# A change to a kernel

A Trainium2 kernel in Tile for eight cores. Each change is traced through the code before it is run; then its result is given, and at the end why.

## The reference

~~~python
import numpy as np
import jax
import jax.numpy as jnp
def _softmax(x, axis=-1):
    return jax.nn.softmax(x, axis=axis)
def _gelu(x):
    return jax.nn.gelu(x, approximate=True)
def _silu(x):
    return jax.nn.silu(x)
def _sigmoid(x):
    return jax.nn.sigmoid(x)
def _layernorm(x, axis=-1, eps=1e-05):
    m = jnp.mean(x, axis=axis, keepdims=True)
    v = jnp.var(x, axis=axis, keepdims=True)
    return (x - m) / jnp.sqrt(v + eps)
def _scatter_add(tgt, idx, src, axis=0):
    return tgt.at[idx].add(src)
def _segment_sum(src, seg, n):
    return jax.ops.segment_sum(src, seg, n)
kernel_name = 'mk_sandwich_d1_jaxref_r8_4f4f7a'
def setup_float32(seed: int=0):
    np.random.seed(seed)
    _w = jnp.asarray
    def _L0_attn_setup():
        import jax, jax.numpy as jnp
        import numpy as np
        B, S, D = (4, 128, 128)
        H, M = (16, 64)
        HD = D // H
        key = jax.random.key(0)
        ks = jax.random.split(key, 8)
        return {'query': jax.random.normal(ks[0], (B, S, D), dtype=jnp.float32), 'w_qkv': jax.random.normal(ks[1], (3 * D, D), dtype=jnp.float32) * D ** (-0.5), 'b_qkv': jax.random.normal(ks[2], (3 * D,), dtype=jnp.float32) * 0.02, 'w_out': jax.random.normal(ks[3], (D, D), dtype=jnp.float32) * D ** (-0.5), 'b_out': jax.random.normal(ks[4], (D,), dtype=jnp.float32) * 0.02, 'freq_q': jax.random.normal(ks[5], (H, M, HD), dtype=jnp.float32), 'freq_k': jax.random.normal(ks[6], (H, M, HD), dtype=jnp.float32), 'freq_v': jax.random.normal(ks[7], (H, M, HD), dtype=jnp.float32)}
    _L0_attn_in = _L0_attn_setup()
    def _L0_ffn_setup():
        import jax, jax.numpy as jnp
        import numpy as np
        B, S, H, F, E, K = (2, 128, 128, 256, 8, 2)
        key = jax.random.key(0)
        ks = jax.random.split(key, 5)
        scale_h = 1.0 / np.sqrt(H)
        scale_f = 1.0 / np.sqrt(F)
        return {'inputs': jax.random.normal(ks[0], (B, S, H), dtype=jnp.float32), 'router_w': jax.random.normal(ks[1], (H, E), dtype=jnp.float32) * scale_h, 'w1': jax.random.normal(ks[2], (E, H, F), dtype=jnp.float32) * scale_h, 'w3': jax.random.normal(ks[3], (E, H, F), dtype=jnp.float32) * scale_h, 'w2': jax.random.normal(ks[4], (E, F, H), dtype=jnp.float32) * scale_f}
    _L0_ffn_in = _L0_ffn_setup()
    _d = {'L0_attn_query': _L0_attn_in['query'], 'L0_attn_w_qkv': _L0_attn_in['w_qkv'], 'L0_attn_b_qkv': _L0_attn_in['b_qkv'], 'L0_attn_w_out': _L0_attn_in['w_out'], 'L0_attn_b_out': _L0_attn_in['b_out'], 'L0_attn_freq_q': _L0_attn_in['freq_q'], 'L0_attn_freq_k': _L0_attn_in['freq_k'], 'L0_attn_freq_v': _L0_attn_in['freq_v'], 'L0_ffn_router_w': _L0_ffn_in['router_w'], 'L0_ffn_w1': _L0_ffn_in['w1'], 'L0_ffn_w3': _L0_ffn_in['w3'], 'L0_ffn_w2': _L0_ffn_in['w2']}
    _x0 = _d['L0_attn_query']
    _d['L0_attn_query'] = jax.random.normal(jax.random.fold_in(jax.random.key(0), 1), (8, 512, 128), dtype=_x0.dtype)
    del _x0
    return _d
def reference_float32(L0_attn_query, L0_attn_w_qkv, L0_attn_b_qkv, L0_attn_w_out, L0_attn_b_out, L0_attn_freq_q, L0_attn_freq_k, L0_attn_freq_v, L0_ffn_router_w, L0_ffn_w1, L0_ffn_w3, L0_ffn_w2):
    def _L0_attn_ref(query, w_qkv, b_qkv, w_out, b_out, freq_q, freq_k, freq_v):
        import jax, jax.numpy as jnp
        import numpy as np
        B, S, D = (4, 128, 128)
        H, M = (16, 64)
        HD = D // H
        b, s, d = query.shape
        h, m, hd = freq_q.shape
        fft_base = jnp.fft.fft(jnp.eye(s, dtype=jnp.float32)).astype(jnp.complex64)
        qkv = query @ w_qkv.T + b_qkv
        q, k, v = jnp.split(qkv, 3, axis=-1)
        def heads(x):
            return x.reshape(b, s, h, hd).transpose(0, 2, 1, 3)
        q, k, v = (heads(q), heads(k), heads(v))
        def to_freq(x):
            xc = x.astype(jnp.complex64)
            return jnp.einsum('bhsd,fs->bhfd', xc, jnp.conj(fft_base))
        def filt(xf, w):
            xt = xf[:, :, :m] * w.astype(jnp.complex64)[None]
            return jnp.pad(xt, ((0, 0), (0, 0), (0, s - m), (0, 0)))
        q_fft = filt(to_freq(q), freq_q)
        k_fft = filt(to_freq(k), freq_k)
        v_fft = filt(to_freq(v), freq_v)
        scores = jnp.sum(jnp.real(q_fft * jnp.conj(k_fft)), axis=-1, keepdims=True)
        attn = jax.nn.softmax(scores, axis=2)
        out_fft = attn.astype(jnp.complex64) * v_fft
        out = jnp.real(jnp.einsum('bhfd,fs->bhsd', out_fft, fft_base))
        out = out.transpose(0, 2, 1, 3).reshape(b, s, d)
        return out @ w_out.T + b_out
    def _L0_ffn_ref(inputs, router_w, w1, w3, w2):
        import jax, jax.numpy as jnp
        import numpy as np
        B, S, H, F, E, K = (2, 128, 128, 256, 8, 2)
        b, s, h = inputs.shape
        x = inputs.reshape(-1, h)
        logits = x @ router_w
        top_vals, top_idx = jax.lax.top_k(logits, K)
        importance = jax.nn.softmax(top_vals.astype(jnp.float32), axis=-1).astype(x.dtype)
        one_hot = top_idx[..., None] == jnp.arange(E)[None, None, :]
        combine = jnp.sum(jnp.where(one_hot, importance[..., None], 0.0), axis=1)
        gate = jax.nn.silu(jnp.einsum('th,ehf->etf', x, w1))
        up = jnp.einsum('th,ehf->etf', x, w3)
        expert_out = jnp.einsum('etf,efh->eth', gate * up, w2)
        out = jnp.einsum('te,eth->th', combine, expert_out)
        return out.reshape(b, s, h)
    x = L0_attn_query
    x = x + _layernorm(_L0_attn_ref(_layernorm(x, axis=-1), L0_attn_w_qkv, L0_attn_b_qkv, L0_attn_w_out, L0_attn_b_out, L0_attn_freq_q, L0_attn_freq_k, L0_attn_freq_v), axis=-1)
    x = x + _layernorm(_L0_ffn_ref(_layernorm(x, axis=-1), L0_ffn_router_w, L0_ffn_w1, L0_ffn_w3, L0_ffn_w2), axis=-1)
    return x
_drawn_inputs = setup_float32
def setup_float32(seed=0):
    import zlib
    import numpy as np
    out = dict(_drawn_inputs(seed))
    spreads = {}
    factors = {'L0_attn_b_out': 3.857}
    for name, (base, spread) in spreads.items():
        noise = np.random.default_rng([zlib.crc32(name.encode()), seed]).standard_normal(out[name].shape)
        drawn = base * np.exp(spread * noise) if base else spread * noise
        out[name] = jnp.asarray(drawn.astype(out[name].dtype))
    for name, factor in factors.items():
        out[name] = (out[name] * factor).astype(out[name].dtype)
    return out
def setup_inputs():
    return {k: jnp.asarray(v).astype(jnp.bfloat16) for k, v in setup_float32(0).items()}
def reference(**inputs):
    out = reference_float32(**{k: v.astype(jnp.float32) for k, v in inputs.items()})
    return jax.tree.map(lambda v: v.astype(jnp.bfloat16), out)
~~~

## The kernel

This version passes the check below.

~~~python
from contextlib import ExitStack
import numpy as np
import ml_dtypes
from concourse import mybir
from concourse.libnrt import (
    PhysicalAddress,
    get_dma_mask_from_physical,
    logical_to_physical_core_id,
)
F32 = mybir.dt.float32
BF16 = mybir.dt.bfloat16
ALU = mybir.AluOpType
ACTF = mybir.ActivationFunctionType
AX = mybir.AxisListType
POOL = mybir.EngineType.Pool
SP = mybir.EngineType.SP
S, D, H, M, HD, E, FF = 512, 128, 16, 64, 8, 8, 256
EPS = 1e-5
def input_shard_spec():
    return {"L0_attn_query": (("core_a", "core_b", "hbm"), None, None)}
def _constants():
    t = np.arange(S)
    f = np.arange(M)
    ang = 2.0 * np.pi * ((t[:, None] * f[None, :]) % S) / S
    dft = np.concatenate([np.cos(ang), np.sin(ang)], axis=1)
    dft_p = dft.reshape(128, 4, 128)
    inv = np.ascontiguousarray(dft_p.transpose(2, 1, 0)).reshape(128, 512)
    blk = (np.arange(128)[:, None] // HD == np.arange(128)[None, :] // HD).astype(np.float32)
    c16 = np.concatenate([np.eye(128), np.eye(128) - 1.0 / 128], axis=1).astype(ml_dtypes.bfloat16)
    return (dft_p.reshape(128, 512).astype(np.float32), blk, inv.astype(np.float32),
            inv.astype(ml_dtypes.bfloat16), c16)
def kernel(tc, ins, outs):
    nc = tc.nc
    V, A, P, PE, SY = nc.vector, nc.scalar, nc.gpsimd, nc.tensor, nc.sync
    x_d = ins["L0_attn_query"]
    out_d = outs[0]
    np_dft, np_blk, np_d32, np_d16, np_c16 = _constants()
    dft_d = nc.inline_tensor(np_dft, name="k_dft")
    blk_d = nc.inline_tensor(np_blk, name="k_blk")
    d32_d = nc.inline_tensor(np_d32, name="k_d32")
    d16_d = nc.inline_tensor(np_d16, name="k_d16")
    c16_d = nc.inline_tensor(np_c16, name="k_c16")
    with (
        tc.sbuf_pool(name="sb", bufs=1) as sb,
        tc.sbuf_pool(name="work", bufs=4) as wk,
        tc.psum_pool(name="ps", bufs=1) as ps,
    ):
        _n = [0]
        def T(shape, dt=F32, name=None):
            _n[0] += 1
            return sb.tile(list(shape), dt, name=name or f"t{_n[0]}")
        def PS(tag):
            _n[0] += 1
            return ps.tile([128, 512], F32, name=f"p{_n[0]}", tag=tag, bufs=2)
        recv = T([128, 8, 4, 128], BF16, "recv")
        with tc.manual_schedule(), ExitStack() as stack:
            _body(tc, nc, ins, x_d, out_d, dft_d, blk_d, d32_d, d16_d, c16_d, T, PS, wk, recv, stack)
def _body(tc, nc, ins, x_d, out_d, dft_d, blk_d, d32_d, d16_d, c16_d, T, PS, wk, recv, stack):
    V, A, P, PE, SY = nc.vector, nc.scalar, nc.gpsimd, nc.tensor, nc.sync
    x = T([128, 4, 128], BF16, "x")
    SY.dma_start(out=x[:], in_=x_d[0].rearrange("(p c) d -> p c d", c=4))
    c16 = T([128, 256], BF16, "c16")
    SY.dma_start(out=c16[:], in_=c16_d[:, :])
    wq = T([128, 3, 128], BF16, "wq")
    SY.dma_start(out=wq[:], in_=ins["L0_attn_w_qkv"][:, :].rearrange("(j o) d -> o j d", j=3))
    dft = T([128, 4, 128], F32, "dft")
    SY.dma_start(out=dft[:], in_=dft_d[:, :].rearrange("p (c f) -> p c f", c=4))
    frv = T([128, 128], BF16, "frv")
    P.memset(frv[64:128], 0.0)
    combs = [T([128, 144], BF16, f"comb{h}") for h in range(2)]
    for h in range(2):
        P.memset(combs[h][:], 0.0)
    bq = T([128, 384], BF16, "bq")
    P.memset(bq[:], 0.0)
    fr = T([128, 128], BF16, "fr")
    P.dma_start(out=fr[0:64].rearrange("m (h d) -> m h d", h=H), in_=ins["L0_attn_freq_q"][:, :, :].rearrange("h m d -> m h d"))
    P.dma_start(out=fr[64:128].rearrange("m (h d) -> m h d", h=H), in_=ins["L0_attn_freq_k"][:, :, :].rearrange("h m d -> m h d"))
    P.dma_start(out=frv[0:64].rearrange("m (h d) -> m h d", h=H), in_=ins["L0_attn_freq_v"][:, :, :].rearrange("h m d -> m h d"))
    SY.dma_start(out=bq[0:1, :], in_=ins["L0_attn_b_qkv"][:].rearrange("(a p) -> a p", a=1))
    blk = T([128, 128], F32, "blk")
    SY.dma_start(out=blk[:], in_=blk_d[:, :])
    w1 = T([128, E, FF], BF16, "w1")
    w3 = T([128, E, FF], BF16, "w3")
    w2 = T([128, E, 2, 128], BF16, "w2")
    def load_w2(h):
        SY.dma_start(out=w2[:, 4 * h:4 * h + 4], in_=ins["L0_ffn_w2"][4 * h:4 * h + 4, :, :].rearrange("e (p g) h -> p e g h", g=2))
    load_w2(0)
    wo = T([128, 128], BF16, "wo")
    SY.dma_start(out=wo[:], in_=ins["L0_attn_w_out"][:, :])
    rw = T([128, 8], BF16, "rw")
    SY.dma_start(out=rw[:], in_=ins["L0_ffn_router_w"][:, :])
    bo = T([128, 128], BF16, "bo")
    V.memset(bo[:], 0.0)
    SY.dma_start(out=bo[:, 0:1], in_=ins["L0_attn_b_out"][:].rearrange("(p a) -> p a", a=1))
    load_w2(1)
    d16 = T([128, 4, 128], BF16, "d16")
    SY.dma_start(out=d16[:], in_=d16_d[:, :].rearrange("p (c f) -> p c f", c=4))
    d32 = T([128, 4, 128], F32, "d32")
    SY.dma_start(out=d32[:], in_=d32_d[:, :].rearrange("p (c f) -> p c f", c=4))
    SY.dma_start(out=w1[:], in_=ins["L0_ffn_w1"][:, :, :].rearrange("e h f -> h e f"))
    SY.dma_start(out=w3[:], in_=ins["L0_ffn_w3"][:, :, :].rearrange("e h f -> h e f"))
    ident, center = c16[:, 0:128], c16[:, 128:256]
    A.preload_act_table(ACTF.Abs_reciprocal_sqrt)
    wz = T([128, 512], BF16, "wz")
    V.memset(wz[:], 0.0)
    epst = T([128, 1], F32, "epst")
    V.memset(epst[:], EPS)
    mhalf = T([128, 4], F32, "mhalf")
    V.memset(mhalf[:], -0.5)
    prod = T([128, 2, 65], F32, "prod")
    V.memset(prod[:], 0.0)
    e512 = T([128, 128], BF16, "e512")
    V.memset(e512[:], 0.0)
    V.memset(e512[0:1, 0:1], 512.0)
    def warm(n, cols=512, tag="c"):
        t = PS(tag)
        for _ in range(n):
            PE.matmul(t[:, 0:cols], wz[:, 0:128], wz[:, 0:cols], start=True, stop=True)
    warm(7)
    junk = T([128, 4, 128], BF16, "junk")
    stat = T([128, 4, 2], F32, "stat")
    mean, var1 = stat[:, :, 0], stat[:, :, 1]
    bst = T([128, 3, 6], F32, "bst")
    q3 = T([128, 1], F32, "q3")
    nm3 = T([128, 1], F32, "nm3")
    A.activation(junk[:, 3], x[:, 3], ACTF.Identity, scale=1.0 / 128, accum_out=mean[:, 3:4])
    A.activation(junk[:, 3], x[:, 3], ACTF.Square, scale=128.0 ** -0.5, accum_out=q3[:])
    for c in range(3):
        V.bn_stats(bst[:, c], x[:, c])
    V.scalar_tensor_tensor(nm3[:], mean[:, 3:4], -1.0, mean[:, 3:4], ALU.mult, ALU.mult)
    for c in range(3):
        V.bn_aggr(stat[:, c], bst[:, c])
    V.tensor_tensor(var1[:, 3:4], q3[:], nm3[:], ALU.add)
    r1 = T([128, 4], F32, "r1")
    A.activation(r1[:], var1, ACTF.Abs_reciprocal_sqrt, bias=epst[:])
    A.preload_act_table(ACTF.Exp)
    xh = T([128, 4, 128], F32, "xh")
    for c, eng in ((0, V), (3, P), (1, V), (2, V)):
        eng.tensor_scalar(xh[:, c], x[:, c], mean[:, c:c + 1], r1[:, c:c + 1], ALU.subtract, ALU.mult)
    xc = T([128, 4, 128], F32, "xc")
    P.tensor_tensor(xc[:], x[:], mean.unsqueeze(2).to_broadcast([128, 4, 128]), ALU.subtract)
    hident = T([128, 128], BF16, "hident")
    P.tensor_scalar(hident[:], ident, 0.5, None, ALU.mult)
    wt_ps = PS("g")
    for j in (1, 0, 2):
        PE.matmul(wt_ps[:, j * 128:(j + 1) * 128], wq[:, j], ident, start=True, stop=True)
    xf_ps = PS("u")
    for c in range(4):
        PE.matmul(xf_ps[:, 0:128], xh[:, c], dft[:, c], start=(c == 0), stop=(c == 3))
    wt = T([128, 384], F32, "wt")
    for j in (1, 0, 2):
        A.copy(wt[:, j * 128:(j + 1) * 128], wt_ps[:, j * 128:(j + 1) * 128])
    xf = T([128, 128], F32, "xf")
    V.tensor_copy(xf[:], xf_ps[:, 0:128])
    w2s = T([128, 16], F32, "w2s")
    w2mf = T([128, 16], F32, "w2mf")
    w2c = T([128, E, 2, 128], BF16, "w2c")
    w2f = w2[:].rearrange("p e g h -> p (e g) h")
    w2cf = w2c[:].rearrange("p e g h -> p (e g) h")
    w2h = T([128, 8, 64], F32, "w2h")
    w2q = T([128, 8, 32], F32, "w2q")
    w2o = T([128, 16, 16], F32, "w2o")
    def w2fold(a):
        P.tensor_tensor(w2h[:], w2f[:, a:a + 8, 0:64], w2f[:, a:a + 8, 64:128], ALU.add)
        P.tensor_tensor(w2q[:], w2h[:, :, 0:32], w2h[:, :, 32:64], ALU.add)
        P.tensor_tensor(w2o[:, a:a + 8], w2q[:, :, 0:16], w2q[:, :, 16:32], ALU.add)
    def w2sum(a):
        V.reduce_sum(w2s[:, a:a + 8], w2o[:, a:a + 8], axis=AX.X)
    def w2mean(a):
        V.tensor_scalar(w2mf[:, a:a + 8], w2s[:, a:a + 8], -1.0 / 128, None, ALU.mult)
    def w2sub(a, b):
        P.tensor_tensor(w2cf[:, a:b], w2f[:, a:b], w2mf[:, a:b].unsqueeze(2).to_broadcast([128, b - a, 128]), ALU.add)
    def bias(j, tag):
        t = PS(tag)
        PE.matmul(t[:, 0:128], bq[:, j * 128:(j + 1) * 128], e512[:], start=True, stop=False)
        return t
    def project(j, t):
        PE.matmul(t[:, 0:128], wt[:, j * 128:(j + 1) * 128], xf[:], start=False, stop=True)
        return t[:, 0:128].rearrange("p (r f) -> p r f", r=2)
    w2fold(0)
    w2fold(8)
    xt_ps = PS("y")
    for c in range(4):
        PE.matmul(xt_ps[:, c * 128:(c + 1) * 128], x[:, c], ident, start=True, stop=True)
    xt = T([128, 512], BF16, "xt")
    A.copy(xt[:], xt_ps[:])
    f_ps = PS("g")
    PE.matmul(f_ps[:, 0:128], fr[:], ident, start=True, stop=True)
    kb, qb, vb = bias(1, "u"), bias(0, "g"), bias(2, "c")
    ft = T([128, 192], F32, "ft")
    V.tensor_copy(ft[:, 0:128], f_ps[:, 0:128])
    gqk = T([128, 64], F32, "gqk")
    V.tensor_tensor(gqk[:], ft[:, 0:64], ft[:, 64:128], ALU.mult)
    k_ps = project(1, kb)
    q_ps = project(0, qb)
    v_ps = project(2, vb)
    kg = T([128, 2, 64], F32, "kg")
    V.tensor_tensor(kg[:], k_ps, gqk[:].unsqueeze(1).to_broadcast([128, 2, 64]), ALU.mult)
    rwc_ps = PS("y")
    PE.matmul(rwc_ps[:, 0:8], center, rw[:], start=True, stop=True)
    V.tensor_tensor(prod[:, :, 0:64], q_ps, kg[:], ALU.mult)
    rwc_hi = T([128, 8], BF16, "rwc_hi")
    V.tensor_copy(rwc_hi[:], rwc_ps[:, 0:8])
    rwc_lo = T([128, 8], BF16, "rwc_lo")
    V.tensor_tensor(rwc_lo[:], rwc_ps[:, 0:8], rwc_hi[:], ALU.subtract)
    wo_ps = PS("c")
    PE.matmul(wo_ps[:, 0:128], wo[:], center, start=True, stop=True)
    PE.matmul(wo_ps[:, 144:272], bo[:], center, start=True, stop=True)
    woc = T([128, 128], BF16, "woc")
    boc = T([128, 128], F32, "boc")
    A.copy(woc[:], wo_ps[:, 0:128])
    A.copy(boc[:], wo_ps[:, 144:272])
    PE.matmul(f_ps[:, 128:192], frv[:], ident[:, 0:64], start=True, stop=True)
    sc_ps = PS("u")
    PE.matmul(sc_ps[:, 0:65], blk[:], prod[:, 0], start=True, stop=False)
    PE.matmul(sc_ps[:, 0:65], blk[:], prod[:, 1], start=False, stop=True)
    PE.matmul(wo_ps[:, 128:136], wo[:], rwc_hi[:], start=True, stop=False)
    PE.matmul(wo_ps[:, 128:136], wo[:], rwc_lo[:], start=False, stop=True)
    PE.matmul(wo_ps[:, 272:280], bo[:], rwc_hi[:], start=True, stop=False)
    PE.matmul(wo_ps[:, 272:280], bo[:], rwc_lo[:], start=False, stop=True)
    V.tensor_copy(ft[:, 128:192], f_ps[:, 128:192])
    nmx = T([128, 1], F32, "nmx")
    V.reduce_max(nmx[:], sc_ps[:, 0:65], axis=AX.X, negate=True)
    ex = T([128, 65], F32, "ex")
    den0 = T([128, 1], F32, "den0")
    A.activation(ex[:], sc_ps[:, 0:65], ACTF.Exp, bias=nmx[:], accum_out=den0[:])
    xz_ps = PS("y")
    for c in range(4):
        PE.matmul(xz_ps[:, c * 8:c * 8 + 8], xt[:, c * 128:(c + 1) * 128], rwc_hi[:], start=True, stop=False)
        PE.matmul(xz_ps[:, c * 8:c * 8 + 8], xt[:, c * 128:(c + 1) * 128], rwc_lo[:], start=False, stop=True)
    warm(20, 128, "y")
    we = T([128, 8], F32, "we")
    V.tensor_copy(we[:], wo_ps[:, 128:136])
    bext = T([128, 8], F32, "bext")
    V.tensor_copy(bext[:], wo_ps[:, 272:280])
    vf = T([128, 2, 64], F32, "vf")
    V.tensor_tensor(vf[:], v_ps, ft[:, 128:192].unsqueeze(1).to_broadcast([128, 2, 64]), ALU.mult)
    den = T([128, 1], F32, "den")
    V.scalar_tensor_tensor(den[:], ex[:, 64:65], float(S - M - 1), den0[:], ALU.mult, ALU.add)
    xz = T([128, 4, 8], F32, "xz")
    V.tensor_copy(xz[:].rearrange("p c e -> p (c e)"), xz_ps[:, 0:32])
    rden = T([128, 1], F32, "rden")
    V.reciprocal(rden[:], den[:])
    o16 = T([128, 2, 64], BF16, "o16")
    o32 = T([128, 2, 64], F32, "o32")
    exb = ex[:, 0:64].unsqueeze(1).to_broadcast([128, 2, 64])
    V.scalar_tensor_tensor(o16[:], exb, rden[:], vf[:], ALU.mult, ALU.mult)
    V.scalar_tensor_tensor(o32[:], exb, rden[:], vf[:], ALU.mult, ALU.mult)
    A.preload_act_table(ACTF.Abs_reciprocal_sqrt)
    ow_ps = PS("u")
    PE.matmul(ow_ps[:, 0:128], o16[:].rearrange("p r f -> p (r f)"), woc[:], start=True, stop=True)
    oe_ps = PS("u")
    PE.matmul(oe_ps[:, 0:8], o32[:].rearrange("p r f -> p (r f)"), we[:], start=True, stop=True)
    w2sum(0)
    ow = T([128, 128], BF16, "ow")
    V.tensor_tensor(ow[:], ow_ps[:, 0:128], boc[:], ALU.add)
    a_ps = [PS("y"), PS("y")]
    for c in range(4):
        PE.matmul(a_ps[c % 2][:, (c // 2) * 128:(c // 2) * 128 + 128], d16[:, c], ow[:], start=True, stop=True)
    w2mean(0)
    w2sub(0, 4)
    w2sub(4, 8)
    oe = T([128, 8], F32, "oe")
    V.tensor_tensor(oe[:], oe_ps[:, 0:8], bext[:], ALU.add)
    az_ps = [PS("u"), PS("u")]
    for c in range(4):
        PE.matmul(az_ps[c // 2][:, (c % 2) * 8:(c % 2) * 8 + 8], d32[:, c], oe[:], start=True, stop=True)
    def a_c(c):
        return a_ps[c % 2][:, (c // 2) * 128:(c // 2) * 128 + 128]
    cc = stack.enter_context(tc.collective(replica_groups=[list(range(8))], shared_outs=[recv[:]], sems=2))
    vp1 = T([128, 4], F32, "vp1")
    V.tensor_scalar(vp1[:], var1, 1.0 + EPS, None, ALU.add)
    qa = T([128, 4], F32, "qa")
    sxa = T([128, 4], F32, "sxa")
    ra = T([128, 4], F32, "ra")
    r2 = T([128, 4], F32, "r2")
    junk2 = T([128, 4, 128], BF16, "junk2")
    hA, hB = slice(0, 2), slice(2, 4)
    t1, t2, v2 = T([128, 4]), T([128, 4]), T([128, 4])
    z, z2, mx, dd, dr, sel, th = (T([128, 4, 8]) for _ in range(7))
    sm = T([128, 4])
    x1c = T([128, 4, 128], BF16, "x1c")
    dg = T([128, 4, 128], BF16, "dg")
    xT = T([128, 512], BF16, "xT")
    def sq(c):
        A.activation(junk[:, c], a_c(c), ACTF.Square, accum_out=qa[:, c:c + 1])
    def sx(c):
        V.scalar_tensor_tensor(junk2[:, c], a_c(c), 1.0 / 64, x[:, c], ALU.mult, ALU.mult, accum_out=sxa[:, c:c + 1])
    def var2(h, k):
        if k == 0:
            V.scalar_tensor_tensor(t1[:, h], ra[:, h], -EPS, sxa[:, h], ALU.mult, ALU.add)
        elif k == 1:
            V.tensor_tensor(t2[:, h], t1[:, h], ra[:, h], ALU.mult)
        else:
            V.tensor_tensor(v2[:, h], t2[:, h], vp1[:, h], ALU.add)
    def residual(c):
        V.scalar_tensor_tensor(x1c[:, c], a_c(c), ra[:, c:c + 1], xc[:, c], ALU.mult, ALU.add)
    def diag(c):
        V.tensor_scalar(dg[:, c], ident, r2[:, c:c + 1], None, ALU.mult)
    def transpose(cs, tag):
        t = PS(tag)
        for i, c in enumerate(cs):
            PE.matmul(t[:, i * 128:(i + 1) * 128], x1c[:, c], dg[:, c], start=True, stop=True)
        return t
    def zed(h, k):
        if k == 0:
            V.tensor_tensor(z[:, h], az_ps[h.start // 2][:, 0:16].rearrange("p (c e) -> p c e", c=2),
                            ra[:, h].unsqueeze(2).to_broadcast([128, 2, 8]), ALU.mult)
        else:
            V.tensor_tensor(z2[:, h], z[:, h], xz[:, h], ALU.add)
    def top2(h):
        for c in range(h.start, h.stop):
            V.max(mx[:, c], z2[:, c])
    def spans(h, k=None):
        if k in (None, 0):
            V.tensor_tensor(sm[:, h], mx[:, h, 0], mx[:, h, 1], ALU.add)
            V.tensor_tensor(sel[:, h], z2[:, h], mx[:, h, 1:2].to_broadcast([128, 2, 8]), ALU.is_ge)
        if k in (None, 1):
            V.scalar_tensor_tensor(dd[:, h], z2[:, h], 2.0, sm[:, h].unsqueeze(2).to_broadcast([128, 2, 8]), ALU.mult, ALU.subtract)
    def scaled(h):
        V.tensor_tensor(dr[:, h], dd[:, h], r2[:, h].unsqueeze(2).to_broadcast([128, 2, 8]), ALU.mult)
    def tanh(h):
        A.activation(th[:, h], dr[:, h], ACTF.Tanh, scale=0.5)
    def combine(h):
        V.scalar_tensor_tensor(combs[h.start // 2][:, 0:16].rearrange("p (c e) -> p c e", c=2), th[:, h], 1.0, sel[:, h], ALU.add, ALU.mult)
    qe = T([128, 2], F32, "qe")
    sq(0)
    sq(1)
    sx(0)
    sx(1)
    A.activation(ra[:, hA], qa[:, hA], ACTF.Abs_reciprocal_sqrt, bias=epst[:], scale=1.0 / 128)
    sq(2)
    sq(3)
    P.tensor_scalar(qe[:], qa[:, hB], 1.0 / 128, EPS, ALU.mult, ALU.add)
    P.tensor_tensor(ra[:, hB], qe[:], mhalf[:, 0:2], ALU.pow)
    var2(hA, 0)
    zed(hA, 0)
    for c in range(2):
        A.activation(r2[:, c:c + 1], ra[:, c:c + 1], ACTF.Abs_reciprocal_sqrt, bias=vp1[:, c:c + 1], scale=t1[:, c:c + 1])
    A.preload_act_table(ACTF.Silu)
    residual(0)
    zed(hA, 1)
    residual(1)
    top2(hA)
    diag(0)
    diag(1)
    warm(12, 256)
    xtA = transpose((0, 1), "g")
    spans(hA)
    sx(2)
    scaled(hA)
    tanh(hA)
    w2sum(8)
    V.tensor_copy(xT[:, 0:256], xtA[:, 0:256])
    w2mean(8)
    w2sub(8, 12)
    sx(3)
    combine(hA)
    ar = T([128, 2, 128], F32, "ar")
    for c in (2, 3):
        A.activation(ar[:, c - 2], a_c(c), ACTF.Identity, scale=ra[:, c:c + 1])
    zed(hB, 0)
    var2(hB, 0)
    var2(hB, 1)
    zed(hB, 1)
    var2(hB, 2)
    P.tensor_tensor(r2[:, hB], v2[:, hB], mhalf[:, 0:2], ALU.pow)
    P.tensor_tensor(x1c[:, hB], ar[:], xc[:, hB], ALU.add)
    top2(hB)
    xs = T([128, E, 512], BF16, "xs")
    sgs, hhs, cbps = {}, {}, {}
    y_ps = {}
    gps = {}
    def silu(i):
        sgs[i] = wk.tile([128, 512], BF16, name=f"sg{i}", tag="sg", bufs=12)
        A.activation(sgs[i][:], gps.pop(i)[:], ACTF.Silu)
    def G(i, silu_now=True, tag="g"):
        hf, e = divmod(i, E)
        g_ps = PS(tag)
        for f2 in range(2):
            PE.matmul(g_ps[:, f2 * 256:f2 * 256 + 256], w1[:, e, f2::2], xT[:, hf * 256:hf * 256 + 256], start=True, stop=True)
        gps[i] = g_ps
        if silu_now:
            silu(i)
    def CB(e, t, k=0):
        for c in range(2):
            PE.matmul(t[:, k * 256 + c * 128:k * 256 + c * 128 + 128],
                      combs[0][:, c * 8 + e:c * 8 + e + 1].to_broadcast([128, 128]), hident[:], start=True, stop=True)
    cbd = T([128, E, 512], BF16, "cbd")
    def spread(hf, e0):
        cols = slice(hf * 256, hf * 256 + 256)
        t = PS("c")
        for c in range(2):
            PE.matmul(t[:, c * 128:c * 128 + 128],
                      combs[hf][:, c * 8:c * 8 + 128], hident[:], start=True, stop=True)
        ct = T([128, 256], BF16, f"combT{hf}")
        A.copy(ct[:], t[:, 0:256])
        for e in range(e0, 8):
            SY.dma_start(out=cbd[:, e, cols], in_=ct[e:e + 1, :].unsqueeze(1).to_broadcast([1, 128, 256]))
    def xs_direct(e, t):
        V.tensor_tensor(xs[:, e, 0:256], t[:, 0:256], xT[:, 0:256], ALU.mult)
    def XS(p):
        hf, q = divmod(p, 4)
        cols = slice(hf * 256, hf * 256 + 256)
        if p in cbps:
            cbs = wk.tile([128, 512], BF16, name=f"cbs{p}", tag="cbs", bufs=3)
            A.copy(cbs[:], cbps[p][:])
            src = cbs[:].rearrange("p (e t) -> p e t", e=2)
        else:
            src = cbd[:, 2 * q:2 * q + 2, cols]
        P.tensor_tensor(xs[:, 2 * q:2 * q + 2, cols], src,
                        xT[:, cols].unsqueeze(1).to_broadcast([128, 2, 256]), ALU.mult)
    def U(i):
        hf, e = divmod(i, E)
        u_ps = PS("u")
        for f2 in range(2):
            PE.matmul(u_ps[:, f2 * 256:f2 * 256 + 256], w3[:, e, f2::2], xs[:, e, hf * 256:hf * 256 + 256], start=True, stop=True)
        hhs[i] = wk.tile([128, 512], BF16, name=f"hh{i}", tag="hh", bufs=6)
        sg, hh = sgs.pop(i), hhs[i]
        if i == 15:
            for c in range(2):
                h3, u3, g3 = (t[:].rearrange("p (f t) -> p f t", f=2)[:, :, c * 128:c * 128 + 128] for t in (hh, u_ps, sg))
                V.tensor_tensor(h3, u3, g3, ALU.mult)
        else:
            V.tensor_tensor(hh[:], u_ps[:], sg[:], ALU.mult)
    def W(i, cs=(0, 1)):
        hf, e = divmod(i, E)
        if e == 0:
            y = PS("y")
            if hf == 0:
                PE.matmul(y[:, 0:256], wz[:, 0:128], wz[:, 0:256], start=True, stop=False)
                y_ps[hf] = [y[:, 0:128], y[:, 128:256]]
            else:
                y_ps[hf] = [y[:, 0:128], PS("c")[:, 0:128]]
        hh = hhs[i]
        for c in cs:
            for f2 in range(2):
                PE.matmul(y_ps[hf][c], hh[:, f2 * 256 + c * 128:f2 * 256 + c * 128 + 128],
                          w2c[:, e, f2], start=(hf == 1 and e == 0 and f2 == 0),
                          stop=(e == E - 1 and f2 == 1 and (hf == 1 or c == 1)))
    x1 = T([128, 4, 128], F32, "x1")
    def addmean(c):
        A.activation(x1[:, c], x1c[:, c], ACTF.Identity, bias=mean[:, c:c + 1])
    yscs = []
    qy = [T([128, 2], F32, f"qy{h}") for h in range(2)]
    ry = [T([128, 2], F32, f"ry{h}") for h in range(2)]
    def squares(hf):
        for c in range(2):
            A.activation(junk[:, c], y_ps[hf][c], ACTF.Square, accum_out=qy[hf][:, c:c + 1])
    def rstd_pow(hf):
        vy = T([128, 2], F32, f"vy{hf}")
        V.tensor_scalar(vy[:], qy[hf][:], 1.0 / 128, EPS, ALU.mult, ALU.add)
        P.tensor_tensor(ry[hf][:], vy[:], mhalf[:, 0:2], ALU.pow)
    def output(hf, c):
        V.scalar_tensor_tensor(recv[:, 0, 2 * hf + c], y_ps[hf][c], ry[hf][:, c:c + 1],
                               x1[:, 2 * hf + c], ALU.mult, ALU.add)
    def gather(hf):
        half = slice(2 * hf, 2 * hf + 2)
        for arm in tc.SwitchCoreId([POOL, SP]):
            r = arm.logical % 8
            base = arm.logical - r
            phys = lambda lg: logical_to_physical_core_id(lg, arm.node_id_4, trn_type="TRN2")
            if r:
                dst = PhysicalAddress.from_phys(phys(base))
                cc.remote_dma(recv[:, r, half], recv[:, 0, half], remote_sem=cc.sems[hf],
                              pid=dst.pnc, routing_id=dst.rid,
                              dma_engine_mask=get_dma_mask_from_physical(phys(arm.logical), phys(base)))
            else:
                out_v = out_d[:, :, :].rearrange("b (p c) d -> p b c d", c=4)
                SY.dma_start(out=out_v[:, 0:1, half], in_=recv[:, 0:1, half])
                cc.wait_entry_barrier(synchronizes=[recv[:, 1:8, half]])
                total = sum(bin(get_dma_mask_from_physical(phys(base + k), phys(base))).count("1") for k in range(1, 8))
                cc.wait_inc(cc.sems[hf], total, acquire=[recv[:, 1:8, half]])
                SY.dma_start(out=out_v[:, 1:8, half], in_=recv[:, 1:8, half])
    G(0, silu_now=False)
    spread(0, 4)
    cb0 = [PS("u"), PS("u")]
    CB(0, cb0[0])
    xs_direct(0, cb0[0])
    CB(1, cb0[1])
    cbps[1] = PS("c")
    CB(2, cbps[1], 0)
    CB(3, cbps[1], 1)
    silu(0)
    spans(hB)
    xs_direct(1, cb0[1])
    G(1, silu_now=False)
    XS(1)
    silu(1)
    scaled(hB)
    U(0)
    G(2, silu_now=False, tag="y")
    tanh(hB)
    silu(2)
    G(3)
    combine(hB)
    U(1)
    G(4, silu_now=False, tag="c")
    W(0)
    spread(1, 0)
    silu(4)
    XS(2)
    XS(3)
    diag(2)
    diag(3)
    G(5, silu_now=False)
    U(2)
    W(1)
    U(3)
    G(6, silu_now=False)
    xtB = transpose((2, 3), "c")
    silu(5)
    A.copy(xT[:, 256:512], xtB[:, 0:256])
    silu(6)
    W(2)
    G(7)
    XS(4)
    XS(5)
    XS(6)
    XS(7)
    done = 3
    for i in range(4, 16):
        U(i)
        if i >= 14:
            lag = 4
        else:
            lag = 1 if i < 7 else 2 if i < 9 else 3
        while done <= i - lag:
            W(done)
            done += 1
        if i == 10:
            squares(0)
        if i + 4 < 16:
            G(i + 4)
        if i in (4, 5):
            for k in (2 * i + 4, 2 * i + 5):
                A.activation(w2cf[:, k], w2f[:, k], ACTF.Identity, bias=w2mf[:, k:k + 1])
        if i in (8, 9, 11, 12):
            addmean(i - 8 if i < 10 else i - 9)
        if i == 11:
            rstd_pow(0)
        if i == 12:
            for c in range(2):
                ysc = wk.tile([128, 128], F32, name=f"ysc{c}", tag="ysc", bufs=2)
                A.activation(ysc[:], y_ps[0][c], ACTF.Identity, scale=ry[0][:, c:c + 1])
                yscs.append(ysc)
        if i == 13:
            for c in range(2):
                P.tensor_tensor(recv[:, 0, c], yscs[c][:], x1[:, c], ALU.add)
            A.preload_act_table(ACTF.Abs_reciprocal_sqrt)
            gather(0)
    W(12, (0,))
    W(13, (0,))
    W(12, (1,))
    W(13, (1,))
    W(14, (0,))
    W(15, (0,))
    W(14, (1,))
    W(15, (1,))
    y0, y1 = y_ps[1]
    yb = T([128, 8], F32, "yb")
    A.activation(junk[:, 0], y0, ACTF.Square, accum_out=qy[1][:, 0:1])
    A.activation(ry[1][:, 0:1], qy[1][:, 0:1], ACTF.Abs_reciprocal_sqrt, bias=epst[:], scale=1.0 / 128)
    V.bn_stats(yb[:, 0:6], y1)
    V.bn_aggr(yb[:, 6:8], yb[:, 0:6])
    A.activation(ry[1][:, 1:2], yb[:, 7:8], ACTF.Abs_reciprocal_sqrt, bias=epst[:])
    output(1, 0)
    output(1, 1)
    gather(1)
~~~

## The check

Each version is built for the chip and then run in the instruction-level simulator with its race detector on. The run must end, and the outputs must be finite and agree with the reference within bounds. A version can fail by a data race, a semaphore race, a deadlock, NaN or inf, wrong values, a read of memory that it has not written, or a refusal by the build. The simulator fills memory that was never written with NaN and refuses most reads of bytes that still belong to an earlier tile. Tile gives a tile its slot at its first write; tiles of one tag take their slots in the order in which the code first writes them, while other ready work may be reordered; a deadlock over slots is found when the kernel is built. The race detector takes semaphore waits and drains, with what follows from them, as order. Queue order serves between TensorE's matmuls and transposes, except in the row-tile case below; on another engine it does not order a compute instruction's write after an earlier compute instruction's read, whatever the distance. It also counts as data races, when nothing orders them, two engines on one PSUM bank and 32-partition quadrant, reads included; two matmuls from different row tiles of one tiling mode into one bank and quadrant; and two Pool instructions in which different Q7 cores both read or both write the same 16 partitions, the cores being counted from each operand's start partition. A wait on an engine's compute instruction covers its earlier compute instructions. Most reads of SBUF or PSUM bytes last written under another tensor's name are refused, padding included.

## Change 1, to the kernel above

~~~diff
--- before.py
+++ after.py
@@ -280,6 +280,7 @@
     z, z2, mx, dd, dr, sel, th = (T([128, 4, 8]) for _ in range(7))
     sm = T([128, 4])
     x1c = T([128, 4, 128], BF16, "x1c")
+    x1 = T([128, 4, 128], F32, "x1")
     dg = T([128, 4, 128], BF16, "dg")
     xT = T([128, 512], BF16, "xT")
     def sq(c):
@@ -365,7 +366,6 @@
     zed(hB, 1)
     var2(hB, 2)
     P.tensor_tensor(r2[:, hB], v2[:, hB], mhalf[:, 0:2], ALU.pow)
-    P.tensor_tensor(x1c[:, hB], ar[:], xc[:, hB], ALU.add)
     top2(hB)
     xs = T([128, E, 512], BF16, "xs")
     sgs, hhs, cbps = {}, {}, {}
@@ -438,9 +438,6 @@
                 PE.matmul(y_ps[hf][c], hh[:, f2 * 256 + c * 128:f2 * 256 + c * 128 + 128],
                           w2c[:, e, f2], start=(hf == 1 and e == 0 and f2 == 0),
                           stop=(e == E - 1 and f2 == 1 and (hf == 1 or c == 1)))
-    x1 = T([128, 4, 128], F32, "x1")
-    def addmean(c):
-        A.activation(x1[:, c], x1c[:, c], ACTF.Identity, bias=mean[:, c:c + 1])
     yscs = []
     qy = [T([128, 2], F32, f"qy{h}") for h in range(2)]
     ry = [T([128, 2], F32, f"ry{h}") for h in range(2)]
@@ -449,7 +446,7 @@
             A.activation(junk[:, c], y_ps[hf][c], ACTF.Square, accum_out=qy[hf][:, c:c + 1])
     def rstd_pow(hf):
         vy = T([128, 2], F32, f"vy{hf}")
-        V.tensor_scalar(vy[:], qy[hf][:], 1.0 / 128, EPS, ALU.mult, ALU.add)
+        P.tensor_scalar(vy[:], qy[hf][:], 1.0 / 128, EPS, ALU.mult, ALU.add)
         P.tensor_tensor(ry[hf][:], vy[:], mhalf[:, 0:2], ALU.pow)
     def output(hf, c):
         V.scalar_tensor_tensor(recv[:, 0, 2 * hf + c], y_ps[hf][c], ry[hf][:, c:c + 1],
@@ -486,6 +483,7 @@
     xs_direct(1, cb0[1])
     G(1, silu_now=False)
     XS(1)
+    P.tensor_tensor(x1c[:, hB], ar[:], xc[:, hB], ALU.add)
     silu(1)
     scaled(hB)
     U(0)
@@ -513,40 +511,39 @@
     A.copy(xT[:, 256:512], xtB[:, 0:256])
     silu(6)
     W(2)
-    G(7)
+    w2sub(12, 14)
     XS(4)
+    w2sub(14, 16)
     XS(5)
     XS(6)
     XS(7)
+    P.tensor_tensor(x1[:, hB], x1c[:, hB], mean[:, hB].unsqueeze(2).to_broadcast([128, 2, 128]), ALU.add)
     done = 3
     for i in range(4, 16):
+        if i >= 13:
+            W(done)
+            done += 1
         U(i)
-        if i >= 14:
-            lag = 4
-        else:
-            lag = 1 if i < 7 else 2 if i < 9 else 3
-        while done <= i - lag:
+        if i == 4:
+            G(7)
+        lag = 1 if i < 5 else 2 if i < 9 else 3
+        while done <= i - lag and i < 13:
             W(done)
             done += 1
         if i == 10:
             squares(0)
         if i + 4 < 16:
             G(i + 4)
-        if i in (4, 5):
-            for k in (2 * i + 4, 2 * i + 5):
-                A.activation(w2cf[:, k], w2f[:, k], ACTF.Identity, bias=w2mf[:, k:k + 1])
-        if i in (8, 9, 11, 12):
-            addmean(i - 8 if i < 10 else i - 9)
         if i == 11:
             rstd_pow(0)
         if i == 12:
             for c in range(2):
                 ysc = wk.tile([128, 128], F32, name=f"ysc{c}", tag="ysc", bufs=2)
-                A.activation(ysc[:], y_ps[0][c], ACTF.Identity, scale=ry[0][:, c:c + 1])
+                A.activation(ysc[:], y_ps[0][c], ACTF.Identity, bias=mean[:, c:c + 1], scale=ry[0][:, c:c + 1])
                 yscs.append(ysc)
         if i == 13:
             for c in range(2):
-                P.tensor_tensor(recv[:, 0, c], yscs[c][:], x1[:, c], ALU.add)
+                P.tensor_tensor(recv[:, 0, c], yscs[c][:], x1c[:, c], ALU.add)
             A.preload_act_table(ACTF.Abs_reciprocal_sqrt)
             gather(0)
     W(12, (0,))
~~~

### Trace

1. The diff, hunk by hunk.
- `x1` is declared earlier, beside `x1c`.
- `P.tensor_tensor(x1c[:, hB], ar[:], xc[:, hB], ALU.add)` leaves its place after `r2[:, hB]`. It reappears after `XS(1)`.
- `addmean` goes, and with it the ScalarE writer of `x1`.
- `rstd_pow` computes `vy` on Pool instead of VectorE.
- `G(7)` moves from after `W(2)` to after `U(4)` (tags "g" and "sg").
- `w2sub(12, 14)` and `w2sub(14, 16)` replace the four ScalarE writes of `w2cf[:, 12..15]`.
- A Pool add writes `x1[:, hB]`.
- In the loop, the `W` issue changes: a `W(done)` before `U(i)` for `i >= 13`, new lags, and a guard `i < 13` (tags "hh", "y", "c").
- `ysc` gains `bias=mean`, and the `recv` add reads `x1c` instead of `x1`.

2. Moved `x1c[:, hB]`. Does any reader precede the new place? `x1c[:, 2]` and `x1c[:, 3]` are read by `transpose((2, 3), "c")` and by the new `x1` add, both later in the code. Its inputs `ar` (ScalarE) and `xc` (Pool) were written long before. In the Pool queue it follows `XS(1)`, which needs `cbs` from `A.copy` of `cbps[1]`. That copy needs only `CB(2)` and `CB(3)`, which read `combs[0]`. No cycle arises.

3. `x1` without `addmean`. Reads that remain: `output(1, c)` reads `x1[:, 2]` and `x1[:, 3]`, and the new Pool add writes exactly `hB`, 2:4. `recv[:, 0, c]` for c = 0, 1 no longer reads `x1`, so `x1[:, 0:2]` stays unwritten and unread. The first half is `(y*ry + mean) + x1c`, the same sum as before. The Pool operands `x1c`, `mean` broadcast and `x1` are all in SBUF, so the PSUM ban on GpSimd in the Trainium skill's PSUM page is not touched.

4. `vy` on Pool. `qy[hf]` is SBUF, written by `squares(0)` as an accumulator output. `vy` and `ry` are then two Pool instructions on the same partitions from the same start, so each core reads what it wrote itself, and Tile adds any wait. The form matches the legal `qe` line.

5. `w2sub(12, 14)` and `w2sub(14, 16)`. Coverage of `w2cf`: 0:4, 4:8, 8:12, 12:14, 14:16, so 16 rows, all written once. They read `w2mf[:, 12:16]`, written by `w2mean(8)` over columns 8 to 15. The first reader is `W(6)`, which uses rows 12 and 13. Its place is `i = 8`, well after the Pool adds. Sign: `w2mf` holds minus the mean, and the op is an add, so the value agrees with the former Identity plus bias.

6. `G(7)` after `U(4)`. Tag "g" has two buffers, held before by `G(5)` and `G(6)`; `silu(5)` and `silu(6)` are issued before. The slot that `G(7)` wants is freed by `silu(5)`. `G(8)` wants the slot of `G(6)`, freed by `silu(6)`. `U(7)` pops `sgs[7]`, written by the silu inside `G(7)` at `i = 4`. "sg" has 12 buffers, with at most five or so outstanding. This closes.

7. The loop by hand, with `done = 3` at entry.
- `i = 4`: lag 1, limit 3: `W(3)`, done 4.
- `i = 5`: lag 2, limit 3: none.
- `i = 6`: limit 4: `W(4)`, done 5.
- `i = 7`: `W(5)`, done 6.
- `i = 8`: limit 6: `W(6)`, done 7.
- `i = 9`: lag 3, limit 6: none.
- `i = 10`: limit 7: `W(7)`, done 8, then `squares(0)`, with all eight experts of half 0 in.
- `i = 11`: `W(8)`, done 9.
- `i = 12`: `W(9)`, done 10.
- `i = 13`: the new head issues `W(10)`, done 11, then `U(13)`.
- `i = 14`: `W(11)`, done 12.
- `i = 15`: `W(12)`, done 13.

8. Slots of "hh" (6 buffers): `U(i)` needs `hh(i-6)` read out. `U(9)` needs `W(3)`, issued at `i = 4`; `U(10)` needs `W(4)`, at `i = 6`; `U(13)` needs `W(7)`, at `i = 10`; `U(15)` needs `W(9)`, at `i = 12`. Each is issued before, so no slot deadlock appears.

9. What follows the loop? The unchanged tail starts `W(12, (0,))`, `W(13, (0,))`, `W(12, (1,))`, `W(13, (1,))`, then 14 and 15. Is `W(12)` therefore issued twice? At `i = 15` the new head calls `W(12)` with the default `cs=(0, 1)`. In the old loop, `i = 14` had limit 10 (none) and `i = 15` had limit 11, so `W(11)` was the last, and the tail supplied 12 to 15 exactly once. In the new loop the head has no bound by lag, so it reaches 12. The tail does not use `done`, and nothing skips 12.

10. Effect of the second `W(12)`. `e = 4`, `hf = 1`: `start=(hf == 1 and e == 0 and f2 == 0)` is False, so both passes add onto `y_ps[1][0]` and `y_ps[1][1]`. By the Trainium skill's PSUM page, a matmul without the first flag adds where the bit is set, and `W(8)` set these columns in both banks. `hhs[12]` is still live, and the read is ordinary. So no NaN, stale read or race arises; expert 4 is simply counted twice for chunks 2 and 3.

11. Does normalisation hide it? `ry[1]` and the `bn_stats` values come from the doubled sum, but the scaling is per token, whereas the doubling affects one of the two chosen experts. For any token that picks expert 4, roughly a quarter of the second half if routing is even, the direction of the row changes: `w4*y4 + wj*yj` becomes `2*w4*y4 + wj*yj`. After normalisation to unit variance, that moves elements by tenths of a unit, far above bf16 rounding.

12. Weighing. The moved Pool adds, `vy`, `G(7)` and the slots of "hh" all close on their writers and order. The doubled `W(12)` is certain on every schedule and raises no error of its own. The forecast is finite outputs that disagree with the reference in chunks 2 and 3.

Verdict before the run: it gives wrong values (chance of passing: 3 in 100).

### Result

The version gave wrong values.

~~~text
AssertionError: relative error 5.589116e-02 > 2e-2
assert 0.05589115605791557 < 0.02
~~~

## Trying a fix

Steps 9 and 10 already found this fault. The relative error 5.589116e-02 against the bound 2e-2 is that double count of expert 4. The repair must leave `W(12)` to the unchanged tail, so the new head under `if i >= 13:` has to stop at `i = 14`.

~~~diff
--- before.py
+++ after.py
@@ -521,5 +521,5 @@
     done = 3
     for i in range(4, 16):
-        if i >= 13:
+        if 13 <= i < 15:
             W(done)
             done += 1
~~~

The head now issues `W(10)` and `W(11)` only, and the tail issues 12 to 15 once per chunk. `U(15)` needs the "hh" slot of tile 9, which `W(9)` frees at `i = 12`, so no slot is lost. The remaining risk is a smaller value error behind the first; the moved Pool adds, the 16 rows of `w2cf` and the mean terms all balance, so a pass is likely. Chance of passing: 95 in 100.

The patched version passed the check.

The pass confirms that the second `W(12)` was the fault, with no other behind it in this check; the patched version was not run on a chip. The patch cures it and gives up `W(12)` ahead of `U(15)`. The try's "must leave `W(12)` to the unchanged tail" is too strong: keeping the head and dropping `W(12, (0,))` and `W(12, (1,))` from the tail also gives one issue per chunk. No run tested the other hunks alone.

## Why change 1 failed

The rule is in the code: each `W(i)` has to be issued once per chunk, because its matmuls add into `y_ps`. Before the change, lag 4 for `i >= 14` protected the tail: it made `W(11)` the loop's last, and the tail supplied 12 to 15.

A chip would be harmed too, since it would execute the same extra additions.

The trace in hindsight. Step 9 decided it, from the trips run by hand in step 7. Recounted, steps 7 to 10 hold, including the old loop ending at `W(11)` and the missing start flag. The failing run settles step 11's question whether normalisation hides the doubling: it does not. The "tenths of a unit" there was an estimate, and no run shows the error per element. No second fault was named, and none showed: the patched version passed with the moved Pool adds, `vy` on Pool, `G(7)` at `i = 4` and the `w2sub` adds all in place, so the closures of steps 2 to 6 and 8 agree with the check.

To carry over. When a software-pipelined loop gets an extra issue point, a new lag or a new guard, run its counter to the last trip and compare it with the items the fixed tail after the loop issues, so that each accumulating matmul group is issued exactly once.
